# A change to a kernel

A Trainium2 kernel in raw Bass. Each change is traced through the code before it is run; then its result is given, and at the end why.

## The inputs

From the reference program:

~~~python
kernel_name = 'mk_flamingo_gated_d2_seqx_r8_1a248c'
~~~

The reference program's inputs, by name, type and shape:

~~~text
x: float32 [64, 128, 128]
ctx_1024: float32 [64, 77, 128]
g_xattn: float32 [2]
g_ffn: float32 [2]
L0_xattn_gamma: float32 [128]
L0_xattn_beta: float32 [128]
L0_xattn_Wq: float32 [128, 512]
L0_xattn_Wkv: float32 [128, 1024]
L0_xattn_Wout: float32 [512, 128]
L0_ffn_Wg: float32 [128, 16]
L0_ffn_bg: float32 [16]
L0_ffn_bias: float32 [16]
L0_ffn_W1: float32 [16, 128, 256]
L0_ffn_b1: float32 [16, 256]
L0_ffn_W2: float32 [16, 256, 128]
L0_ffn_b2: float32 [16, 128]
L1_xattn_Wq: float32 [128, 128]
L1_xattn_bq: float32 [128]
L1_xattn_Wk: float32 [128, 128]
L1_xattn_bk: float32 [128]
L1_xattn_Wv: float32 [128, 128]
L1_xattn_bv: float32 [128]
L1_xattn_Wo: float32 [128, 128]
L1_xattn_bo: float32 [128]
L1_ffn_kernel: bfloat16 [128, 128]
L1_ffn_input_scale: float32 [1]
L1_ffn_kernel_scale: float32 [1]
L1_ffn_bias: bfloat16 [128]
~~~

## The kernel

This version passes the check below. Parts that the changes do not touch are left out, as marked.

~~~python
import concourse.bass as bass
from concourse import mybir
from contextlib import ExitStack
F32 = mybir.dt.float32
BF16 = mybir.dt.bfloat16
I32 = mybir.dt.int32
ALU = mybir.AluOpType
ACT = mybir.ActivationFunctionType
X = mybir.AxisListType.X
P = 128
class Step:
    def __init__(self, value, place, count, turn=None, per_turn=2):
        self.value, self.place, self.count, self.turn, self.per_turn = value, place, count, turn, per_turn
    def at(self, lag):
        if isinstance(self.value, int):
            b = self.value - lag
            return b if 0 <= b < self.count else None
        return self.value - lag
    def par(self, lag):
        return (self.place - lag) % 2
    def ring(self, lag, size):
        return (self.place - lag) % size
    def seen(self, lag, now=0):
        n = self.value - lag + now
        return min(max(n, 0), self.count) if isinstance(n, int) else n
def run_steps(engine, count, first, last, peeled, body, per_turn=2):
    if peeled:
        for t in range(first, last):
            body(Step(t, t % per_turn, count))
    else:
        assert first % per_turn == 0 and last % per_turn == 0
        with engine.Fori(first // per_turn, last // per_turn) as turn:
            for p in range(per_turn):
                body(Step(turn * per_turn + p, p, count, turn, per_turn))
def wait_free(engine, sem, value):
    if isinstance(value, int) and value <= 0:
        return
    engine.wait_ge(sem, value)
class Experts:
    def __init__(self, engine, table):
        self.engine, self.table, self.words = engine, table, {}
    def of(self, t, lag):
        if isinstance(t.value, int):
            word, k = divmod(t.at(lag), 4)
            key = word
        else:
            group, k = divmod(t.place - lag, 4)
            word = t.turn * (t.per_turn // 4) + group
            key = ("turn", group)
            if t.place == 0:
                self.words = {}
        if key not in self.words:
            self.words[key] = self.engine.value_load(self.table[0:1, bass.ds(word, 1)], min_val=0, max_val=0xFFFF)
        return (self.words[key] >> (4 * k)) & 15
def wait_edge(engine, t, sem, value):
    if isinstance(t.value, int):
        wait_free(engine, sem, value)
def flamingo_two_layers(nc, a, out, xs_dram, ys_dram):
    NB, N, D = a["x"].shape
    J = a["ctxT"].shape[2]
    H0 = 8
    DH0 = a["WqT"].shape[0]
    HD0 = H0 * DH0
    H1, DH1 = 16, D // 16
    NE, EH = a["b1"].shape
    EPS = 1e-5
    NCH = 2
    CB = NB // NCH
    NT = (2 * CB * N + NE * (P - 1)) // P
    GT = 4
    NT += -NT % (4 * GT)
    NG_B = NT // GT
    HB0 = H0 // 2
    VW1 = DH1 + 1
    GH = 4
    NG = H1 // GH
    HH = H1 // 2
    KEYS = P // GH
    NKB = J // KEYS
    JR = J - NKB * KEYS
    RR = 2 * JR * GH
    NP = NG // 2
    assert NKB == 2 and RR <= P
    SETUP_STEPS = 23
    KT_AT = (NKB + 1) * D
    LOOP0 = 8
    LAST_LAG_A, LAST_LAG_B, LAST_LAG_C = 7, 6, 11
    LOOPB = 32
    LOOPC = 16
    TURN = 8
    ROUTE0 = CB + LAST_LAG_A
    ROUTE0 += -ROUTE0 % TURN
    ctx = ExitStack()
    with ctx:
        def sb(name, shape, dt=F32):
            return ctx.enter_context(nc.sbuf_tensor(name, shape, dt))
        def sem(name):
            return ctx.enter_context(nc.semaphore(name))
        XR = sb("residual", [P, NB, D])
        XN = sb("moe_in", [P, NB, D])
        W1s = sb("w1", [P, NE, EH])
        W2s = sb("w2", [P, NE, 2, D])
        b1s = sb("b1_rows", [P, NE, EH])
        b2s = sb("b2_rows", [P, NE, D])
        LG = sb("logits", [P, NB, NE])
        WT = [sb(f"gate_w{k}", [P, NB]) for k in range(2)]
        POS = [sb(f"slot{k}", [P, NB], I32) for k in range(2)]
        ETI = sb("tile_experts", [1, NCH * NT // 4], I32)
        ident = sb("ident", [P, P])
        identb = sb("identb", [P, P], BF16)
        ltri = sb("before", [P, P], BF16)
# ... lines 112 to 144 left out
        ZR, ZP = NT * P // CB, P // 2
        zt = sb("zeros", [ZP, ZR // ZP * D])
        PS = ctx.enter_context(nc.psum_tensor("PS", [P, 8, 512], F32))
        AW = 14700
        arena = sb("arena", [P, AW])
        class Carver:
            def __init__(self):
                self.at = 0
            def __call__(self, width, parts=P):
                v = arena[0:parts, self.at:self.at + width]
                self.at += width
                assert self.at <= AW, self.at
                return v
# ... lines 158 to 168 left out
        KA = [ca(H0 * 2 * J) for _ in range(2)]
# ... lines 170 to 190 left out
        rtM = ca(NE * CB // 2).bitcast(BF16)
        rti = ca(NE).bitcast(I32)
        cb = Carver()
        cb.at = after_scatter
        xsb = [cb(GT * D).rearrange("p (k d) -> p k d", d=D) for _ in range(2)]
        xsT = [cb(D) for _ in range(2)]
        hb = [cb(EH) for _ in range(2)]
        hT = [cb(EH) for _ in range(2)]
        yb = [cb(GT * D).rearrange("p (k d) -> p k d", d=D) for _ in range(2)]
        cc = Carver()
        S1 = cc(H1 * J)
        P1 = [cc(H1 * J) for _ in range(2)]
        PT1 = cc((NG * NKB + NP) * P)
# ... lines 204 to 236 left out
        cs.at = after_a
# ... lines 238 to 242 left out
        names = """w_loaded w1_loaded moe_loaded ms consts mask_made
            t0_mm t0_cp tanh_made kq_step bv_mm lb_made xs_zeroed0 xs_zeroed1
            x_loaded ctx_loaded stats1 agg1 rst1 rs1_made xn1_made xT1_mm xT1_cp KA_mm KA_cp V0_mm V0_cp S0_mm mx0_made
            S0_sub exp0 sm0_made rd0_made P0_made PT0_mm PT0_cp OT0_mm OT0_cp Y0_mm x1_made
            stats2 agg2 rst2 rs2_made xn2_made XN_kept xT2_mm xT2_cp lg_mm lg_made
            ro pick ro_e ro_cnt ro_et ro_done ro_exp idx_made scat_made0 scat_made1
            xs_loaded0 xs_loaded1 xsT_mm xsT_cp h_mm h_made hT_mm hT_cp y_mm y_made ys_stored0 ys_stored1
            gi_made gy_made0 gy_made1 ctxc_loaded ctxr_made u_made x2_made x2b_made stats3 agg3 rst3 rs3_made xn3_made xT3_mm xT3_cp
            QT_mm QT_cp KT_mm KB_made V1_mm V1_cp S1_mm mx1_made S1_sub exp1
            PT1_mm PT1_cp O1_mm rd1_made O1_cp OT1_mm OT1_cp Y1_mm x3_made stats4 agg4 rst4 rs4_made xb4_made
            m4_made c4_made t4_made q4_made n4_made xq4_made xqT_mm xqT_cp y4_mm y4_made y4b_made ob_made out_stored0 out_stored1""".split()
        s = {n: sem(n) for n in names}
        block = ctx.enter_context(nc.Block())
        xs_flat = [xs_dram[c] for c in range(NCH)]
        ys_flat = [ys_dram[c] for c in range(NCH)]
        x_rows = a["x"].rearrange("b n d -> (b n) d")
        out_rows = out.rearrange("b n d -> (b n) d")
        w1_rows = a["W1"].rearrange("e d h -> (e d) h")
        w2_rows = a["W2"].rearrange("e h d -> (e h) d")
        ctx_rows = a["ctxT"].rearrange("b d j -> (b d) j")
        def apart(engine):
            engine.nop(nofuse=True)
        def row(ap, parts=P):
            return ap.rearrange("(o n) -> o n", o=1).to_broadcast([parts, ap.shape[0]])
        def col(ap):
            return ap.rearrange("(n o) -> n o", o=1)
        def route_spans():
            return [(0, LOOP0, True), (LOOP0, ROUTE0, False), None,
                    (ROUTE0, ROUTE0 + TURN, True), (ROUTE0 + TURN, NB, False),
                    (NB, NB + LAST_LAG_A, True)]
        def spans(count, lead, lag):
            return [(0, lead, True), (lead, count, False), (count, count + lag, True)]
        def c_spans():
            return [(0, LOOPC, True), (LOOPC, CB, False), (CB, NB, False), (NB, NB + LAST_LAG_C, True)]
# ... lines 277 to 286 left out
        def _(sp):
            def load_x(b):
                wait_free(sp, s["x_loaded"], b * 16)
                sp.dma_start(XR[:, bass.ds(b, 1), :].rearrange("p o d -> p (o d)"),
                             x_rows[bass.ds(b * N, N), :]).then_inc(s["x_loaded"], 16)
            def load_ctx_pair(k, p):
                wait_free(sp, s["ctx_loaded"], k * 16)
                apart(sp)
                wait_free(sp, s["V0_mm"], 2 * k - 2)
                sp.dma_start(ctxa[p].rearrange("p (i j) -> p i j", i=2),
                             ctx_rows[bass.ds(k * 2 * D, 2 * D), :].rearrange("(i p) j -> p i j", i=2)).then_inc(s["ctx_loaded"], 16)
            def load_ctx(b, dst, loaded, free):
                wait_free(sp, s[loaded], b * 16)
                apart(sp)
                wait_free(sp, s[free], b - 1)
                sp.dma_start(dst, ctx_rows[bass.ds(b * D, D), :]).then_inc(s[loaded], 16)
# ... lines 303 to 308 left out
            def clear(c, b):
                sp.dma_start(xs_flat[c][bass.ds(b * ZR, ZR), :].rearrange("(p r) d -> p (r d)", p=ZP),
                             zt[:, :]).then_inc(s[f"xs_zeroed{c}"], 16)
# ... lines 312 to 324 left out
            with sp.Fori(CB // 4, NB // 4) as turn:
                for p in range(4):
                    if p % 2 == 0:
                        load_ctx_pair(turn * 2 + p // 2, p // 2)
                    load_x(turn * 4 + p)
                    clear(1, turn * 4 + (p - CB))
                    e = turn * 2 + (p // 2 - CB // 2)
                    if p % 2 == 0:
                        sp.dma_start(W1s[:, bass.ds(e, 1), :].rearrange("p o h -> p (o h)"),
                                     w1_rows[bass.ds(e * D, D), :]).then_inc(s["moe_loaded"], 16)
                        sp.dma_start(W2s[:, bass.ds(e, 1), :, :].rearrange("p o c d -> p (o c) d"),
                                     w2_rows[bass.ds(e * EH, EH), :].rearrange("(c p) d -> p c d", p=P)).then_inc(s["moe_loaded"], 16)
                    else:
                        sp.dma_start(b1s[:, bass.ds(e, 1), :].rearrange("p o h -> p (o h)"),
                                     a["b1"][bass.ds(e, 1), :].to_broadcast([P, EH])).then_inc(s["moe_loaded"], 16)
                        sp.dma_start(b2s[:, bass.ds(e, 1), :].rearrange("p o h -> p (o h)"),
                                     a["b2"][bass.ds(e, 1), :].to_broadcast([P, D])).then_inc(s["moe_loaded"], 16)
            def scattered(c):
                sp.wait_ge(s[f"xs_zeroed{c}"], 16 * CB)
                for p in range(2):
                    sp.wait_ge(s[f"scat_made{p}"], 16 * CB * (c + 1))
            def load_group(c, g, p):
                wait_free(sp, s[f"xs_loaded{p}"], (g - p) * 8)
                apart(sp)
                wait_free(sp, s["xsT_mm"], (g - 1) * GT)
                sp.dma_start(xsb[p], xs_flat[c][bass.ds((g - c * NG_B) * (GT * P), GT * P), :].rearrange(
                    "(k p) d -> p k d", p=P)).then_inc(s[f"xs_loaded{p}"], 16)
            def store_group(c, g, p):
                sp.wait_ge(s["y_made"], g * GT + GT)
                apart(sp)
                wait_free(sp, s[f"ys_stored{p}"], (g - p) * 8)
                sp.dma_start(ys_flat[c][bass.ds((g - c * NG_B) * (GT * P), GT * P), :].rearrange("(k p) d -> p k d", p=P),
                             yb[p]).then_inc(s[f"ys_stored{p}"], 16)
            for c in range(NCH):
                scattered(c)
                for g in range(c * NG_B, c * NG_B + 4):
                    load_group(c, g, g % 2)
                    if g >= 2:
                        store_group((g - 2) // NG_B, g - 2, g % 2)
                with sp.Fori(c * NG_B // 2 + 2, (c + 1) * NG_B // 2) as turn:
                    for p in range(2):
                        load_group(c, turn * 2 + p, p)
                        store_group(c, turn * 2 + (p - 2), p)
            for g in range(NCH * NG_B - 2, NCH * NG_B):
                store_group(NCH - 1, g, g % 2)
            sp.wait_ge(s["lg_made"], NB)
            load_ctx(0, ctxc[0], "ctxc_loaded", "V1_mm")
            load_ctx(1, ctxc[1], "ctxc_loaded", "V1_mm")
            def store_out(b, p):
                sp.wait_ge(s["ob_made"], b + 1)
                wait_free(sp, s[f"out_stored{p}"], (b - p) * 8)
                sp.dma_start(out_rows[bass.ds(b * N, N), :], ob[p]).then_inc(s[f"out_stored{p}"], 16)
# ... lines 377 to 387 left out
        def _(pool):
            g = nc.gpsimd
            g.memset(ident[:, :], 0.0).then_inc(s["ms"], 1)
            g.memset(identb[:, :], 0.0).then_inc(s["ms"], 1)
            g.memset(ltri[:, :], 0.0).then_inc(s["ms"], 1)
# ... lines 393 to 419 left out
            def rstd(mv, rs, agg, mid, made, b, scale, shift, last_use):
                pool.wait_ge(s[agg], b + 1)
                wait_free(pool, s[last_use], b - 1)
                apart(pool)
                g.tensor_scalar(rs[:, 0:1], mv[:, 1:2], scale, shift, ALU.mult, ALU.add).then_inc(s[mid], 1)
                pool.wait_ge(s[mid], b + 1)
                g.tensor_tensor(rs[:, 1:2], rs[:, 0:1], mhalf[:, :], ALU.pow).then_inc(s[made], 1)
            def scatter(c, b, p):
                bb = b + c * CB
                wait_free(pool, s[f"scat_made{p}"], (bb - p) * 16)
                g.tensor_copy(scat[p], XN[:, bass.ds(bb, 1), :].rearrange("q o d -> q (o d)")).then_inc(s["idx_made"], 1)
                for k in range(2):
                    g.tensor_copy(si[2 * p + k], POS[k][:, bass.ds(bb, 1)]).then_inc(s["idx_made"], 1)
                pool.wait_ge(s["idx_made"], bb * 3 + 3)
                apart(pool)
                for k in range(2):
                    g.indirect_dma_start(out=xs_flat[c][:, :], out_offset=bass.IndirectOffsetOnAxis(ap=si[2 * p + k], axis=0),
                                         in_=scat[p], in_offset=None).then_inc(s[f"scat_made{p}"], 16)
# ... lines 438 to 452 left out
            for span in route_spans():
                if span is None:
                    pool.wait_ge(s["ro_done"], 1)
                    pool.wait_ge(s["xs_zeroed0"], 16 * CB)
                    continue
                first, last, peeled = span
                def step(t):
                    step_a(t)
                    if first >= ROUTE0:
                        v = t.value - ROUTE0
                        scatter(0, v, t.par(ROUTE0))
                run_steps(pool, NB, first, last, peeled, step, TURN)
            for b in range(NB + LAST_LAG_A - ROUTE0, CB):
                scatter(0, b, b % 2)
            pool.wait_ge(s["ro_done"], 2)
            pool.wait_ge(s["xs_zeroed1"], 16 * CB)
            pool.wait_ge(s["XN_kept"], NB)
# ... lines 470 to 477 left out
            def gather(b, p, c):
                wait_free(pool, s["x2_made"], b - 1)
                for k in range(2):
                    g.tensor_copy(gi[k][p], POS[k][:, bass.ds(b, 1)]).then_inc(s["gi_made"], 1)
                pool.wait_ge(s["gi_made"], b * 2 + 2)
                apart(pool)
                for k in range(2):
                    g.indirect_dma_start(out=gy[k][p], out_offset=None, in_=ys_flat[c][:, :],
                                         in_offset=bass.IndirectOffsetOnAxis(ap=gi[k][p], axis=0)).then_inc(s[f"gy_made{p}"], 16)
            def step_c(t):
                if (b := t.at(2)) is not None:
# ... lines 489 to 517 left out
            for first, last, peeled in c_spans():
                if first in (0, CB):
                    for p in range(2):
                        pool.wait_ge(s[f"ys_stored{p}"], (NCH if first else 1) * NG_B // 2 * 16)
                def step(t):
                    t.chunk = 0 if first < CB else 1
                    step_c(t)
                run_steps(pool, NB, first, last, peeled, step, TURN)
        @block.scalar
        def _(act):
            A = nc.scalar
            def cp(o, i, done):
                A.activation(o, i, ACT.Copy).then_inc(s[done], 1)
# ... lines 531 to 567 left out
            def route(c):
                act.wait_ge(s["ro_e"], c + 1)
                A.activation(rt["e"], rt["s"], ACT.Exp).then_inc(s["ro_exp"], 1)
            for span in route_spans():
                if span is None:
                    route(0)
                else:
                    run_steps(act, NB, *span, step_a, TURN)
            route(1)
            def step_b(t):
                if (b := t.at(4)) is not None:
                    p = t.par(4)
                    act.wait_ge(s["hT_mm"], b + 1)
                    wait_edge(act, t, s["y_mm"], b - 1)
                    A.activation(hT[p], PS[:, 4 + p, 0:EH], ACT.Relu).then_inc(s["hT_cp"], 1)
                if (b := t.at(0)) is not None:
                    act.wait_ge(s["xsT_mm"], b + 1)
                    wait_edge(act, t, s["h_mm"], b - 1)
                    cp(xsT[t.par(0)], PS[:, t.par(0), 0:D], "xsT_cp")
            for span in spans(NCH * NT, LOOPB, LAST_LAG_B):
                run_steps(act, NCH * NT, *span, step_b, LOOPB)
            act.wait_ge(s["w1_loaded"], 16 * len(loads1))
            act.wait_ge(s["ms"], 11)
            def step_c(t):
                def take_p(b, k):
                    width = 2 * NKB * P
                    act.wait_ge(s["PT1_mm"], 3 * b + k + 1)
                    if k < NP:
                        cp(PT1[:, k * width:(k + 1) * width], PS[:, 4 + k, 0:width], "PT1_cp")
                    else:
                        cp(PT1[0:RR, NP * width:], PS[0:RR, 6, 0:NP * P], "PT1_cp")
                def take_exp(b, p, i):
                    half = slice(i * HH * J, (i + 1) * HH * J)
                    act.wait_ge(s["S1_sub"], 2 * b + i + 1)
                    src = S1[:, half].rearrange("q (g w) -> q g w", g=2)
                    whole, n = NKB * P, 2 * NKB * P
                    A.activation(P1[p][:, half][:, 0:n].rearrange("q (g w) -> q g w", g=2), src[:, :, 0:whole],
                                 ACT.Exp, scale=DH1 ** -0.5).then_inc(s["exp1"], 1)
                    A.activation(P1[p][:, half][:, n:].rearrange("q (g w) -> q g w", g=2), src[:, :, whole:],
                                 ACT.Exp, scale=DH1 ** -0.5).then_inc(s["exp1"], 1)
# ... lines 608 to 625 left out
                if (b := t.at(3)) is not None:
                    act.wait_ge(s["QT_mm"], b + 1)
                    wait_free(act, s["S1_mm"], 2 * (b - 1))
                    for q in range(NG):
                        strip = slice(32 * q, 32 * q + 32)
                        A.activation(QT1[t.par(3)][strip, q * D:(q + 1) * D], PS[strip, 6, 0:D], ACT.Identity,
                                     bias=bq1[strip, 0:1]).then_inc(s["QT_cp"], 1)
                if (b := t.at(4)) is not None:
                    take_exp(b, t.par(4), 1)
# ... lines 635 to 649 left out
        def _(dve):
            V = nc.vector
            chain = {"kq_step": 0, "ro": 0}
            def link(ins, name):
                chain[name] += 1
                ins.then_inc(s[name], 1)
                dve.wait_ge(s[name], chain[name])
            def res(b):
                return XR[:, bass.ds(b, 1), :].rearrange("q o d -> q (o d)")
# ... lines 659 to 662 left out
            def stats(src, st, mv, sname, aname, b, last_use):
                wait_free(dve, s[aname], b)
                apart(dve)
                V.bn_stats(st, src).then_inc(s[sname], 1)
                dve.wait_ge(s[sname], b + 1)
                wait_free(dve, s[last_use], b - 1)
                apart(dve)
                V.bn_aggr(mv, st).then_inc(s[aname], 1)
            def normed(o, src, mv, rs, done):
                V.tensor_scalar(o, src, mv[:, 0:1], rs[:, 1:2], ALU.subtract, ALU.mult).then_inc(s[done], 1)
# ... lines 673 to 730 left out
                def then(ins, i):
                    ins.then_inc(s["pick"], 1)
                    dve.wait_ge(s["pick"], n + i)
# ... lines 734 to 746 left out
            def route(c):
                lo = c * CB
                eq = LG[:, lo:lo + CB, :]
                dve.wait_ge(s["pick"], 3 * (lo + CB))
                V.tensor_tensor(rt["s"], rt["v1"], rt["v0"], ALU.subtract).then_inc(s["ro_e"], 1)
                dve.wait_ge(s["ro_cnt"], c + 1)
                link(V.tensor_tensor_scan(rt["cum"], nfirst[:, :, :].rearrange("q e b -> q (e b)"), PS[:, 1, :],
                                          0.0, ALU.mult, ALU.add), "ro")
                link(V.tensor_scalar(rti, eb(rt["cum"])[:, :, CB - 1], float(P - 1), None, ALU.add), "ro")
                link(V.tensor_scalar(rti, rti, -P, None, ALU.bitwise_and), "ro")
                link(V.tensor_copy(rt["pad"], rti), "ro")
                link(V.tensor_tensor_scan(rt["inc"], one16, rt["pad"], 0.0, ALU.mult, ALU.add), "ro")
                link(V.tensor_tensor(rt["base"], rt["inc"], rt["pad"], ALU.subtract), "ro")
                link(V.tensor_scalar(rt["le"], rt["inc"], tau[:, 0:1], None, ALU.is_le), "ro")
                link(V.tensor_reduce(rt["et"], rt["le"], X, ALU.add), "ro")
                V.tensor_scalar(rt["et"], rt["et"], float(NE - 1), None, ALU.min).then_inc(s["ro_et"], 1)
                link(V.tensor_tensor(rt["pos"], rt["cum"], PS[:, 0, :], ALU.add), "ro")
                link(V.tensor_tensor(eb(rt["pos"]), eb(rt["pos"]),
                                     rt["base"].rearrange("q (e o) -> q e o", o=1).to_broadcast([P, NE, CB]), ALU.add), "ro")
                for k in range(2):
                    link(V.tensor_tensor(eq, be(rt[f"oh{k}"]), rt["pos"].rearrange("q (e b) -> q b e", e=NE),
                                         ALU.mult), "ro")
                    link(V.tensor_reduce(rt["m"], eq, X, ALU.add), "ro")
                    link(V.tensor_copy(POS[k][:, lo:lo + CB], rt["m"]), "ro")
                dve.wait_ge(s["ro_exp"], c + 1)
                link(V.tensor_scalar(rt["s"], rt["e"], 1.0, None, ALU.add), "ro")
                link(V.reciprocal(rt["s"], rt["s"]), "ro")
                link(V.tensor_scalar(WT[0][:, lo:lo + CB], rt["s"], tg[:, 2:3], None, ALU.mult), "ro")
                link(V.tensor_tensor(WT[1][:, lo:lo + CB], WT[0][:, lo:lo + CB], rt["e"], ALU.mult), "ro")
                dve.wait_ge(s["ro_et"], 2 * c + 2)
                e4 = PS[0:1, 2, 0:P].rearrange("o (w k) -> o w k", k=4)
                link(V.tensor_copy(rt["pk"][0:1, :].rearrange("o (w k) -> o w k", k=4), e4), "ro")
                pk = rt["pk"][0:1, :].rearrange("o (w h k) -> o (w h) k", h=2, k=2)
                pairs = rt["pk2"][0:1, :]
                link(V.scalar_tensor_tensor(pairs, pk[:, :, 1], 16.0, pk[:, :, 0], ALU.mult, ALU.add), "ro")
                pq = pairs.rearrange("o (w h) -> o w h", h=2)
                words = NT // 4
                V.scalar_tensor_tensor(ETI[:, c * words:(c + 1) * words], pq[:, 0:words, 1], 256.0, pq[:, 0:words, 0],
                                       ALU.mult, ALU.add).then_inc(s["ro_done"], 1)
            for span in route_spans():
                if span is None:
# ... lines 788 to 792 left out
                def step(t):
                    t.chunk = 0 if first < ROUTE0 else 1
                    step_a(t)
# ... lines 796 to 819 left out
            link(V.tensor_scalar(ksc, ksc, FP8_LEAST, FP8_ROUND, ALU.max, ALU.mult), "kq_step")
            link(V.tensor_tensor(ksq, ksz, ksc, ALU.add), "kq_step")
            link(V.tensor_tensor(ksq, ksq, ksc, ALU.subtract), "kq_step")
            link(V.tensor_scalar(ksz, ksz, FP8_TOP, 0.0, ALU.mult, ALU.mult), "kq_step")
            link(V.tensor_tensor(kq[:, :], ksq, ksz, ALU.add), "kq_step")
            assert chain["kq_step"] == SETUP_STEPS
            dve.wait_ge(s["moe_loaded"], 4 * 16 * NE)
            dve.wait_ge(s["ro_done"], NCH)
            experts = Experts(dve, ETI)
            def step_b(t):
                if (b := t.at(6)) is not None:
                    p = t.par(6)
                    e = experts.of(t, 6)
                    dve.wait_ge(s["y_mm"], b + 1)
                    k = t.ring(6, 2 * GT)
                    if k % GT == 0:
                        wait_free(dve, s[f"ys_stored{k // GT}"], (b - k) * 2)
                        apart(dve)
                    V.tensor_tensor(yb[k // GT][:, k % GT, :], PS[:, 6 + p, 0:D],
                                    b2s[:, bass.ds(e, 1), :].rearrange("q o h -> q (o h)"), ALU.add).then_inc(s["y_made"], 1)
                if (b := t.at(2)) is not None:
                    p = t.par(2)
                    e = experts.of(t, 2)
                    dve.wait_ge(s["h_mm"], b + 1)
                    wait_edge(dve, t, s["hT_mm"], b - 1)
                    V.tensor_tensor(hb[p], PS[:, 2 + p, 0:EH],
                                    b1s[:, bass.ds(e, 1), :].rearrange("q o h -> q (o h)"), ALU.add).then_inc(s["h_made"], 1)
            for span in spans(NCH * NT, LOOPB, LAST_LAG_B):
                run_steps(dve, NCH * NT, *span, step_b, LOOPB)
            def gather_stats(src, st, sname, aname, b):
                wait_free(dve, s[aname], b)
                apart(dve)
                V.bn_stats(st, src).then_inc(s[sname], 1)
            def join_stats(st, mv, sname, aname, b, last_use):
                dve.wait_ge(s[sname], b + 1)
                wait_free(dve, s[last_use], b - 1)
                apart(dve)
                V.bn_aggr(mv, st).then_inc(s[aname], 1)
            def step_c(t):
                gh = NG // 2
                def largest(i):
                    if (b := t.at(4)) is not None:
                        sv = PS[:, gh * i:gh * (i + 1), 0:GH * J].rearrange("q g (j h) -> q g h j", j=J)
                        dve.wait_ge(s["S1_mm"], 2 * b + i + 1)
                        wait_free(dve, s["S1_sub"], 2 * b + i - 1)
                        V.tensor_reduce(mx1[:, HH * i:HH * (i + 1)].rearrange("q (g h) -> q g h", g=gh), sv, X,
                                        ALU.max).then_inc(s["mx1_made"], 1)
                def less_largest(i):
                    if (b := t.at(4)) is not None:
                        sv = PS[:, gh * i:gh * (i + 1), 0:GH * J].rearrange("q g (j h) -> q g j h", j=J)
                        dve.wait_ge(s["mx1_made"], 2 * b + i + 1)
                        wait_free(dve, s["exp1"], 2 * (2 * b + i - 1))
                        V.tensor_tensor(S1[:, HH * J * i:HH * J * (i + 1)].rearrange("q (g j h) -> q g j h", g=gh, j=J), sv,
                                        mx1[:, HH * i:HH * (i + 1)].rearrange("q (g o h) -> q g o h", g=gh, o=1).to_broadcast(
                                            [P, gh, J, GH]), ALU.subtract).then_inc(s["S1_sub"], 1)
# ... lines 875 to 974 left out
        def _(pe):
            T = nc.tensor
            def mm(o, l, r, start=True, stop=True):
                return T.matmul(o, l, r, start=start, stop=stop)
            pe.wait_ge(s["w_loaded"], 16 * len(loads))
# ... lines 980 to 985 left out
            def step_a(t):
# ... lines 987 to 996 left out
                if (b := t.at(7)) is not None:
                    p = t.par(7)
                    pe.wait_ge(s["xn2_made"], b + 1)
                    wait_free(pe, s["lg_made"], b)
                    T.transpose(PS[:, 5, 0:D], xn2[p], ident[:, :]).then_inc(s["xT2_mm"], 1)
                if (b := t.at(2)) is not None:
                    p = t.par(2)
                    wait_edge(pe, t, s["xT1_cp"], b + 1)
                    pe.wait_ge(s["KA_cp"], b + 2 - t.ring(2, 2))
                    wait_free(pe, s["S0_sub"], b)
                    keys = KA[t.ring(2, 4) // 2].rearrange("p (h i j) -> p h i j", h=H0, i=2)
# ... lines 1008 to 1020 left out
                def keys_through(bank):
                    if (b := t.at(0)) is not None:
                        half = t.ring(0, 2)
                        if bank == 0:
                            if half == 0:
                                pe.wait_ge(s["ctx_loaded"], b * 8 + 16)
                            wait_free(pe, s["KA_cp"], b)
                        for h in range(2 * bank, 2 * bank + 2):
                            last = mm(PS[:, 6 + bank, (h % 2) * 2 * J:(h % 2 + 1) * 2 * J],
                                      T0[:, half * (H0 // 2) + h, :], ctxa[t.ring(0, 4) // 2])
                        if bank == 1:
                            last.then_inc(s["KA_mm"], 1)
                keys_through(0)
                if (b := t.at(2)) is not None:
                    i = t.ring(2, 2)
                    wait_edge(pe, t, s["V0_cp"], b)
                    wait_edge(pe, t, s["PT0_cp"], 2 * t.seen(4, 1))
                    mm(PS[0:J, 2, :], ctxa[t.ring(2, 4) // 2][:, i * J:(i + 1) * J], wv0[:, :]).then_inc(s["V0_mm"], 1)
                keys_through(1)
                if (b := t.at(1)) is not None:
# ... lines 1041 to 1043 left out
                    wait_edge(pe, t, s["PT0_cp"], 2 * t.seen(4, 1))
                    T.transpose(PS[:, 3, 0:D], xn1[p], ident[:, :]).then_inc(s["xT1_mm"], 1)
                if (b := t.at(7)) is not None:
                    p = t.par(7)
                    pe.wait_ge(s["xT2_cp"], b + 1)
                    mm(PS[:, 5, D:D + NE], xT2[p], wgs[:, :]).then_inc(s["lg_mm"], 1)
                if (b := t.at(4)) is not None:
                    p = t.par(4)
# ... lines 1052 to 1056 left out
            def route(c):
                pe.wait_ge(s["pick"], 3 * CB * (c + 1))
                pe.wait_ge(s["S0_sub"], ROUTE0 - 2 if c == 0 else NB)
                pe.wait_ge(s["V0_cp"], ROUTE0 - 2 if c == 0 else NB)
                pe.wait_ge(s["PT0_cp"], 2 * (ROUTE0 - 4 if c == 0 else NB))
                mm(PS[:, 0, :], ltri[:, :], rtM)
                mm(PS[:, 1, :], onesb[:, :], rtM).then_inc(s["ro_cnt"], 1)
                pe.wait_ge(s["ro_et"], 2 * c + 1)
                mm(PS[0:1, 2, 0:P], rt["et"], ident[:, :]).then_inc(s["ro_et"], 1)
                pe.wait_ge(s["ro_done"], c + 1)
            for span in route_spans():
                if span is None:
# ... lines 1069 to 1072 left out
            pe.wait_ge(s["w1_loaded"], 16 * len(loads1))
            pe.wait_ge(s["kq_step"], 1)
            pe.wait_ge(s["xT1_cp"], NB)
            pe.wait_ge(s["PT0_cp"], 2 * NB)
            mm(PS[:, 3, 0:D], bv1b[:, :], wo1[:, :]).then_inc(s["bv_mm"], 1)
            pe.wait_ge(s["kq_step"], 2)
            pe.wait_ge(s["moe_loaded"], 4 * 16 * NE)
            for last in ("OT0_cp", "KA_cp", "xT1_cp", "V0_cp", "x1_made", "xT2_cp", "lg_made"):
                pe.wait_ge(s[last], NB)
            experts = Experts(pe, ETI)
            def step_b(t):
                if (b := t.at(6)) is not None:
                    p = t.par(6)
                    e = experts.of(t, 6)
                    pe.wait_ge(s["hT_cp"], b + 1)
                    wait_free(pe, s["y_made"], b - 1)
                    for q in range(2):
                        last = mm(PS[:, 6 + p, 0:D], hT[p][:, q * P:(q + 1) * P],
                                  W2s[:, bass.ds(e, 1), q, :].rearrange("q o d -> q (o d)"), start=(q == 0), stop=(q == 1))
                    last.then_inc(s["y_mm"], 1)
                if (b := t.at(4)) is not None:
                    p = t.par(4)
                    pe.wait_ge(s["h_made"], b + 1)
                    wait_edge(pe, t, s["hT_cp"], b - 1)
                    for q in range(2):
                        last = T.transpose(PS[:, 4 + p, q * P:(q + 1) * P], hb[p][:, q * P:(q + 1) * P], ident[:, :])
                    last.then_inc(s["hT_mm"], 1)
                if (b := t.at(2)) is not None:
                    p = t.par(2)
                    e = experts.of(t, 2)
                    pe.wait_ge(s["xsT_cp"], b + 1)
                    wait_edge(pe, t, s["h_made"], b - 1)
                    mm(PS[:, 2 + p, 0:EH], xsT[p], W1s[:, bass.ds(e, 1), :].rearrange("q o h -> q (o h)")).then_inc(s["h_mm"], 1)
                if (b := t.at(0)) is not None:
                    p = t.par(0)
                    k = t.ring(0, 2 * GT)
                    if k % GT == 0:
                        pe.wait_ge(s[f"xs_loaded{k // GT}"], (b - k) * 2 + 16)
                    wait_edge(pe, t, s["xsT_cp"], b - 1)
                    T.transpose(PS[:, p, 0:D], xsb[k // GT][:, k % GT, :], ident[:, :]).then_inc(s["xsT_mm"], 1)
            for span in spans(NCH * NT, LOOPB, LAST_LAG_B):
                run_steps(pe, NCH * NT, *span, step_b, LOOPB)
            pe.wait_ge(s["y_made"], NCH * NT)
            pe.wait_ge(s["ms"], 11)
            pe.wait_ge(s["kq_step"], SETUP_STEPS)
            pe.wait_ge(s["w1_loaded"], 16 * len(loads1))
            def step_c(t):
                def scores(q):
                    if (b := t.at(4)) is not None:
                        p = t.par(4)
                        if q == 0:
                            pe.wait_ge(s["QT_cp"], NG * b + NG)
                            pe.wait_ge(s["KB_made"], b + 1)
                        if q % 2 == 0:
                            wait_edge(pe, t, s["S1_sub"], 2 * b + q // 2 - 1)
                        ins = mm(PS[:, q, 0:GH * J], QT1[p][:, q * D:(q + 1) * D], KB1[p])
                        if q % 2 == 1:
                            ins.then_inc(s["S1_mm"], 1)
                def transpose_whole(k):
                    if (b := t.at(5)) is not None:
                        if k == 0:
                            pe.wait_ge(s["exp1"], 4 * b + 2)
                        else:
                            wait_edge(pe, t, s["exp1"], 4 * b + 4)
                        for i in range(2 * NKB):
                            at = k * HH * J + i * P
                            last = T.transpose(PS[:, 4 + k, i * P:(i + 1) * P], P1[t.par(5)][:, at:at + P], ident[:, :])
                        last.then_inc(s["PT1_mm"], 1)
                def transpose_shared():
                    if (b := t.at(5)) is not None:
                        for k in range(NP):
                            last = T.transpose(PS[0:RR, 6, k * P:(k + 1) * P],
                                               P1[t.par(5)][:, (k + 1) * HH * J - RR:(k + 1) * HH * J], ident[:, :])
                        last.then_inc(s["PT1_mm"], 1)
# ... lines 1147 to 1166 left out
                def bank5_free(now):
                    wait_edge(pe, t, s["x3_made"], t.seen(6))
                    wait_edge(pe, t, s["y4_made"], t.seen(9))
                    wait_edge(pe, t, s["KB_made"], t.seen(3, now))
                    if now:
                        wait_free(pe, s["V1_cp"], 2 * t.seen(4, 1))
                    else:
                        wait_edge(pe, t, s["V1_cp"], 2 * t.seen(4))
                def bank6_free(now):
                    wait_edge(pe, t, s["OT1_cp"], t.seen(6, now))
                    wait_edge(pe, t, s["xqT_cp"], t.seen(9, now))
# ... lines 1178 to 1185 left out
                if (b := t.at(6)) is not None:
                    pe.wait_ge(s["O1_cp"], b + 1)
                    T.transpose(PS[:, 6, 0:D], O1[t.par(6)], ident[:, :]).then_inc(s["OT1_mm"], 1)
                if (b := t.at(9)) is not None:
                    pe.wait_ge(s["xq4_made"], b + 1)
# ... lines 1191 to 1201 left out
                if (b := t.at(4)) is not None:
# ... lines 1203 to 1205 left out
                    for c in range(NKB):
                        mm(PS[:, 5, c * D:(c + 1) * D], cx[:, c * P:(c + 1) * P], wv1[:, :])
                    mm(PS[0:RR, 5, NKB * D:(NKB + 1) * D], cx[:, NKB * P:NKB * P + RR], wv1[:, :]).then_inc(s["V1_mm"], 1)
                if (b := t.at(3)) is not None:
                    pe.wait_ge(s["ctxc_loaded"], b * 16 + 16)
                    mm(PS[:, 5, KT_AT:KT_AT + J], wk1[:, :], ctxc[t.par(3)]).then_inc(s["KT_mm"], 1)
                scores(2)
                if t.at(5) is not None:
# ... lines 1214 to 1219 left out
                if (b := t.at(3)) is not None:
                    wait_edge(pe, t, s["xT3_cp"], b + 1)
                    wait_free(pe, s["PT1_cp"], 3 * t.seen(5, 1))
                    bank6_free(1)
                    mm(PS[:, 6, 0:D], wq1[:, :], xT3[t.par(3)]).then_inc(s["QT_mm"], 1)
                attend(1)
                attend(2)
# ... lines 1227 to 1229 left out
                if (b := t.at(6)) is not None:
                    wait_edge(pe, t, s["OT1_cp"], b + 1)
                    mm(PS[:, 5, 0:D], OT1[t.par(6)], wo1[:, :]).then_inc(s["Y1_mm"], 1)
                if (b := t.at(9)) is not None:
                    wait_edge(pe, t, s["xqT_cp"], b + 1)
                    mm(PS[:, 5, D:2 * D], xqT4[t.par(9)], kq[:, :]).then_inc(s["y4_mm"], 1)
                if (b := t.at(2)) is not None:
                    pe.wait_ge(s["xn3_made"], b + 1)
# ... lines 1238 to 1240 left out
                    wait_edge(pe, t, s["xT3_cp"], b)
                    T.transpose(PS[:, 6, 0:D], xn3[t.par(2)], ident[:, :]).then_inc(s["xT3_mm"], 1)
            for span in c_spans():
                run_steps(pe, NB, *span, step_c, TURN)
EXP_BITS = 0x7F800000
FP8_LEAST = 2.0 ** -6
FP8_ROUND = 1.5 * 2.0 ** 20
FP8_TOP = 3.4028234e38 / 464.5
_INS = {"x": "x", "g_xattn": "g_xattn", "g_ffn": "g_ffn", "gamma": "L0_xattn_gamma", "beta": "L0_xattn_beta",
        "Wout": "L0_xattn_Wout", "Wg": "L0_ffn_Wg", "bg": "L0_ffn_bg", "bias": "L0_ffn_bias",
        "W1": "L0_ffn_W1", "b1": "L0_ffn_b1", "W2": "L0_ffn_W2", "b2": "L0_ffn_b2",
        "Wq1": "L1_xattn_Wq", "bq1": "L1_xattn_bq", "Wk1": "L1_xattn_Wk", "bk1": "L1_xattn_bk",
        "Wv1": "L1_xattn_Wv", "bv1": "L1_xattn_bv", "Wo1": "L1_xattn_Wo", "bo1": "L1_xattn_bo",
        "kernel": "L1_ffn_kernel", "input_scale": "L1_ffn_input_scale", "kernel_scale": "L1_ffn_kernel_scale",
        "ffn_bias": "L1_ffn_bias"}
def kernel(**inputs):
    import numpy as np
    import concourse.bacc as bacc
    from concourse.bass_utils import run_bass_kernel_spmd
    data = {name: np.ascontiguousarray(inputs[full]) for name, full in _INS.items()}
    heads, dh = 8, 64
    wq, wkv = np.asarray(inputs["L0_xattn_Wq"]), np.asarray(inputs["L0_xattn_Wkv"])
    d, inner = wq.shape
    data["WqT"] = np.ascontiguousarray(wq.reshape(d, heads, dh).transpose(2, 1, 0)).reshape(dh, heads * d)
    data["WkT"] = np.ascontiguousarray(wkv[:, :inner].reshape(d, heads, dh).transpose(2, 1, 0)).reshape(dh, heads * d)
    data["Wv"] = np.ascontiguousarray(wkv[:, inner:])
    data["ctxT"] = np.ascontiguousarray(np.asarray(inputs["ctx_1024"]).transpose(0, 2, 1))
    nc = bacc.Bacc("TRN2", target_bir_lowering=False, num_devices=1)
    aps, arrays = {}, {}
    for name, v in data.items():
        arrays[f"in_{name}"] = v
        aps[name] = nc.dram_tensor(f"in_{name}", v.shape, mybir.dt.from_np(v.dtype), kind="ExternalInput").ap()
    out = nc.dram_tensor("out", data["x"].shape, F32, kind="ExternalOutput").ap()
# ... lines 1274 to 1276 left out
    xs = [nc.dram_tensor(f"moe_rows{c}", (nt * 128, dd), F32, kind="Internal").ap() for c in range(2)]
    ys = [nc.dram_tensor(f"moe_results{c}", (nt * 128, dd), F32, kind="Internal").ap() for c in range(2)]
# ... lines 1279 to 1282 left out
~~~

## The check

Each version is built for the chip and then run in the instruction-level simulator with its race detector on. The run must end, and the outputs must be finite and agree with the reference within bounds. A version can fail by a data race, a semaphore race, a deadlock, NaN or inf, wrong values, a read of memory that it has not written, or a refusal by the build. The simulator fills memory that was never written with NaN and refuses most reads of bytes that still belong to an earlier tile.

## Change 1, to the kernel above

~~~diff
--- before.py
+++ after.py
@@ -62,7 +62,7 @@
     DH0 = a["WqT"].shape[0]
     HD0 = H0 * DH0
     H1, DH1 = 16, D // 16
-    NE, EH = a["b1"].shape
+    NE, EH = a["b2"].shape[0], a["W2"].shape[1]
     EPS = 1e-5
     NCH = 2
     CB = NB // NCH
@@ -84,7 +84,7 @@
     SETUP_STEPS = 23
     KT_AT = (NKB + 1) * D
     LOOP0 = 8
-    LAST_LAG_A, LAST_LAG_B, LAST_LAG_C = 7, 6, 11
+    LAST_LAG_A, LAST_LAG_B, LAST_LAG_C = 7, 4, 11
     LOOPB = 32
     LOOPC = 16
     TURN = 8
@@ -98,9 +98,8 @@
             return ctx.enter_context(nc.semaphore(name))
         XR = sb("residual", [P, NB, D])
         XN = sb("moe_in", [P, NB, D])
-        W1s = sb("w1", [P, NE, EH])
+        w1c = sb("w1_tile", [P, 2 * GT, EH + 2])
         W2s = sb("w2", [P, NE, 2, D])
-        b1s = sb("b1_rows", [P, NE, EH])
         b2s = sb("b2_rows", [P, NE, D])
         LG = sb("logits", [P, NB, NE])
         WT = [sb(f"gate_w{k}", [P, NB]) for k in range(2)]
@@ -194,7 +193,6 @@
         cb.at = after_scatter
         xsb = [cb(GT * D).rearrange("p (k d) -> p k d", d=D) for _ in range(2)]
         xsT = [cb(D) for _ in range(2)]
-        hb = [cb(EH) for _ in range(2)]
         hT = [cb(EH) for _ in range(2)]
         yb = [cb(GT * D).rearrange("p (k d) -> p k d", d=D) for _ in range(2)]
         cc = Carver()
@@ -246,18 +244,19 @@
             S0_sub exp0 sm0_made rd0_made P0_made PT0_mm PT0_cp OT0_mm OT0_cp Y0_mm x1_made
             stats2 agg2 rst2 rs2_made xn2_made XN_kept xT2_mm xT2_cp lg_mm lg_made
             ro pick ro_e ro_cnt ro_et ro_done ro_exp idx_made scat_made0 scat_made1
-            xs_loaded0 xs_loaded1 xsT_mm xsT_cp h_mm h_made hT_mm hT_cp y_mm y_made ys_stored0 ys_stored1
+            xs_loaded0 xs_loaded1 xsT_mm xsT_cp hT_mm hT_cp0 hT_cp1 y_mm y_made ys_stored0 ys_stored1
             gi_made gy_made0 gy_made1 ctxc_loaded ctxr_made u_made x2_made x2b_made stats3 agg3 rst3 rs3_made xn3_made xT3_mm xT3_cp
             QT_mm QT_cp KT_mm KB_made V1_mm V1_cp S1_mm mx1_made S1_sub exp1
             PT1_mm PT1_cp O1_mm rd1_made O1_cp OT1_mm OT1_cp Y1_mm x3_made stats4 agg4 rst4 rs4_made xb4_made
             m4_made c4_made t4_made q4_made n4_made xq4_made xqT_mm xqT_cp y4_mm y4_made y4b_made ob_made out_stored0 out_stored1""".split()
+        names += [f"w1_staged{k}" for k in range(2 * GT)]
         s = {n: sem(n) for n in names}
         block = ctx.enter_context(nc.Block())
         xs_flat = [xs_dram[c] for c in range(NCH)]
         ys_flat = [ys_dram[c] for c in range(NCH)]
         x_rows = a["x"].rearrange("b n d -> (b n) d")
         out_rows = out.rearrange("b n d -> (b n) d")
-        w1_rows = a["W1"].rearrange("e d h -> (e d) h")
+        w1_rows = a["W1b1"].rearrange("e d h -> (e d) h")
         w2_rows = a["W2"].rearrange("e h d -> (e h) d")
         ctx_rows = a["ctxT"].rearrange("b d j -> (b d) j")
         def apart(engine):
@@ -330,13 +329,9 @@
                     clear(1, turn * 4 + (p - CB))
                     e = turn * 2 + (p // 2 - CB // 2)
                     if p % 2 == 0:
-                        sp.dma_start(W1s[:, bass.ds(e, 1), :].rearrange("p o h -> p (o h)"),
-                                     w1_rows[bass.ds(e * D, D), :]).then_inc(s["moe_loaded"], 16)
                         sp.dma_start(W2s[:, bass.ds(e, 1), :, :].rearrange("p o c d -> p (o c) d"),
                                      w2_rows[bass.ds(e * EH, EH), :].rearrange("(c p) d -> p c d", p=P)).then_inc(s["moe_loaded"], 16)
                     else:
-                        sp.dma_start(b1s[:, bass.ds(e, 1), :].rearrange("p o h -> p (o h)"),
-                                     a["b1"][bass.ds(e, 1), :].to_broadcast([P, EH])).then_inc(s["moe_loaded"], 16)
                         sp.dma_start(b2s[:, bass.ds(e, 1), :].rearrange("p o h -> p (o h)"),
                                      a["b2"][bass.ds(e, 1), :].to_broadcast([P, D])).then_inc(s["moe_loaded"], 16)
             def scattered(c):
@@ -355,14 +350,26 @@
                 wait_free(sp, s[f"ys_stored{p}"], (g - p) * 8)
                 sp.dma_start(ys_flat[c][bass.ds((g - c * NG_B) * (GT * P), GT * P), :].rearrange("(k p) d -> p k d", p=P),
                              yb[p]).then_inc(s[f"ys_stored{p}"], 16)
+            def stage_group(g, p):
+                wait_free(sp, s["hT_cp0"], (g - 1) * GT)
+                wait_free(sp, s["hT_cp1"], (g - 1) * GT)
+                word = sp.value_load(ETI[0:1, bass.ds(g, 1)], min_val=0, max_val=0xFFFF)
+                for k in range(GT):
+                    e = (word >> (4 * k)) & 15
+                    sp.dma_start(w1c[:, p * GT + k, :], w1_rows[bass.ds(e * D, D), :]).then_inc(s[f"w1_staged{p * GT + k}"], 16)
             for c in range(NCH):
+                sp.wait_ge(s["ro_done"], c + 1)
+                stage_group(c * NG_B, 0)
                 scattered(c)
                 for g in range(c * NG_B, c * NG_B + 4):
+                    if g > c * NG_B:
+                        stage_group(g, g % 2)
                     load_group(c, g, g % 2)
                     if g >= 2:
                         store_group((g - 2) // NG_B, g - 2, g % 2)
                 with sp.Fori(c * NG_B // 2 + 2, (c + 1) * NG_B // 2) as turn:
                     for p in range(2):
+                        stage_group(turn * 2 + p, p)
                         load_group(c, turn * 2 + p, p)
                         store_group(c, turn * 2 + (p - 2), p)
             for g in range(NCH * NG_B - 2, NCH * NG_B):
@@ -575,14 +582,15 @@
                     run_steps(act, NB, *span, step_a, TURN)
             route(1)
             def step_b(t):
-                if (b := t.at(4)) is not None:
-                    p = t.par(4)
-                    act.wait_ge(s["hT_mm"], b + 1)
-                    wait_edge(act, t, s["y_mm"], b - 1)
-                    A.activation(hT[p], PS[:, 4 + p, 0:EH], ACT.Relu).then_inc(s["hT_cp"], 1)
+                if (b := t.at(2)) is not None:
+                    p = t.par(2)
+                    act.wait_ge(s["hT_mm"], 2 * b + 1)
+                    wait_free(act, s["y_mm"], b - 1)
+                    A.activation(hT[p][:, 0:P], PS[:, 2 + p, 0:P], ACT.Relu,
+                                 bias=w1c[:, t.ring(2, 2 * GT), EH:EH + 1]).then_inc(s["hT_cp0"], 1)
                 if (b := t.at(0)) is not None:
                     act.wait_ge(s["xsT_mm"], b + 1)
-                    wait_edge(act, t, s["h_mm"], b - 1)
+                    wait_free(act, s["hT_mm"], 2 * b - 2)
                     cp(xsT[t.par(0)], PS[:, t.par(0), 0:D], "xsT_cp")
             for span in spans(NCH * NT, LOOPB, LAST_LAG_B):
                 run_steps(act, NCH * NT, *span, step_b, LOOPB)
@@ -823,15 +831,15 @@
             link(V.tensor_scalar(ksz, ksz, FP8_TOP, 0.0, ALU.mult, ALU.mult), "kq_step")
             link(V.tensor_tensor(kq[:, :], ksq, ksz, ALU.add), "kq_step")
             assert chain["kq_step"] == SETUP_STEPS
-            dve.wait_ge(s["moe_loaded"], 4 * 16 * NE)
+            dve.wait_ge(s["moe_loaded"], 2 * 16 * NE)
             dve.wait_ge(s["ro_done"], NCH)
             experts = Experts(dve, ETI)
             def step_b(t):
-                if (b := t.at(6)) is not None:
-                    p = t.par(6)
-                    e = experts.of(t, 6)
+                if (b := t.at(4)) is not None:
+                    p = t.par(4)
+                    e = experts.of(t, 4)
                     dve.wait_ge(s["y_mm"], b + 1)
-                    k = t.ring(6, 2 * GT)
+                    k = t.ring(4, 2 * GT)
                     if k % GT == 0:
                         wait_free(dve, s[f"ys_stored{k // GT}"], (b - k) * 2)
                         apart(dve)
@@ -839,11 +847,10 @@
                                     b2s[:, bass.ds(e, 1), :].rearrange("q o h -> q (o h)"), ALU.add).then_inc(s["y_made"], 1)
                 if (b := t.at(2)) is not None:
                     p = t.par(2)
-                    e = experts.of(t, 2)
-                    dve.wait_ge(s["h_mm"], b + 1)
-                    wait_edge(dve, t, s["hT_mm"], b - 1)
-                    V.tensor_tensor(hb[p], PS[:, 2 + p, 0:EH],
-                                    b1s[:, bass.ds(e, 1), :].rearrange("q o h -> q (o h)"), ALU.add).then_inc(s["h_made"], 1)
+                    dve.wait_ge(s["hT_mm"], 2 * b + 2)
+                    wait_edge(dve, t, s["y_mm"], b - 1)
+                    V.tensor_scalar(hT[p][:, P:2 * P], PS[:, 4 + p, 0:P], w1c[:, t.ring(2, 2 * GT), EH + 1:EH + 2], 0.0,
+                                    ALU.add, ALU.max).then_inc(s["hT_cp1"], 1)
             for span in spans(NCH * NT, LOOPB, LAST_LAG_B):
                 run_steps(dve, NCH * NT, *span, step_b, LOOPB)
             def gather_stats(src, st, sname, aname, b):
@@ -1076,33 +1083,30 @@
             pe.wait_ge(s["PT0_cp"], 2 * NB)
             mm(PS[:, 3, 0:D], bv1b[:, :], wo1[:, :]).then_inc(s["bv_mm"], 1)
             pe.wait_ge(s["kq_step"], 2)
-            pe.wait_ge(s["moe_loaded"], 4 * 16 * NE)
+            pe.wait_ge(s["moe_loaded"], 2 * 16 * NE)
             for last in ("OT0_cp", "KA_cp", "xT1_cp", "V0_cp", "x1_made", "xT2_cp", "lg_made"):
                 pe.wait_ge(s[last], NB)
             experts = Experts(pe, ETI)
             def step_b(t):
-                if (b := t.at(6)) is not None:
-                    p = t.par(6)
-                    e = experts.of(t, 6)
-                    pe.wait_ge(s["hT_cp"], b + 1)
+                if (b := t.at(4)) is not None:
+                    p = t.par(4)
+                    e = experts.of(t, 4)
+                    pe.wait_ge(s["hT_cp0"], b + 1)
+                    pe.wait_ge(s["hT_cp1"], b + 1)
                     wait_free(pe, s["y_made"], b - 1)
                     for q in range(2):
                         last = mm(PS[:, 6 + p, 0:D], hT[p][:, q * P:(q + 1) * P],
                                   W2s[:, bass.ds(e, 1), q, :].rearrange("q o d -> q (o d)"), start=(q == 0), stop=(q == 1))
                     last.then_inc(s["y_mm"], 1)
-                if (b := t.at(4)) is not None:
-                    p = t.par(4)
-                    pe.wait_ge(s["h_made"], b + 1)
-                    wait_edge(pe, t, s["hT_cp"], b - 1)
-                    for q in range(2):
-                        last = T.transpose(PS[:, 4 + p, q * P:(q + 1) * P], hb[p][:, q * P:(q + 1) * P], ident[:, :])
-                    last.then_inc(s["hT_mm"], 1)
                 if (b := t.at(2)) is not None:
                     p = t.par(2)
-                    e = experts.of(t, 2)
+                    k = t.ring(2, 2 * GT)
                     pe.wait_ge(s["xsT_cp"], b + 1)
-                    wait_edge(pe, t, s["h_made"], b - 1)
-                    mm(PS[:, 2 + p, 0:EH], xsT[p], W1s[:, bass.ds(e, 1), :].rearrange("q o h -> q (o h)")).then_inc(s["h_mm"], 1)
+                    pe.wait_ge(s[f"w1_staged{k}"], (b - k) * 2 + 16)
+                    wait_edge(pe, t, s["hT_cp0"], b - 1)
+                    wait_edge(pe, t, s["hT_cp1"], b - 1)
+                    for q in range(2):
+                        mm(PS[:, 2 + 2 * q + p, 0:P], w1c[:, k, q * P:(q + 1) * P], xsT[p]).then_inc(s["hT_mm"], 1)
                 if (b := t.at(0)) is not None:
                     p = t.par(0)
                     k = t.ring(0, 2 * GT)
@@ -1248,7 +1252,7 @@
 FP8_TOP = 3.4028234e38 / 464.5
 _INS = {"x": "x", "g_xattn": "g_xattn", "g_ffn": "g_ffn", "gamma": "L0_xattn_gamma", "beta": "L0_xattn_beta",
         "Wout": "L0_xattn_Wout", "Wg": "L0_ffn_Wg", "bg": "L0_ffn_bg", "bias": "L0_ffn_bias",
-        "W1": "L0_ffn_W1", "b1": "L0_ffn_b1", "W2": "L0_ffn_W2", "b2": "L0_ffn_b2",
+        "W2": "L0_ffn_W2", "b2": "L0_ffn_b2",
         "Wq1": "L1_xattn_Wq", "bq1": "L1_xattn_bq", "Wk1": "L1_xattn_Wk", "bk1": "L1_xattn_bk",
         "Wv1": "L1_xattn_Wv", "bv1": "L1_xattn_bv", "Wo1": "L1_xattn_Wo", "bo1": "L1_xattn_bo",
         "kernel": "L1_ffn_kernel", "input_scale": "L1_ffn_input_scale", "kernel_scale": "L1_ffn_kernel_scale",
@@ -1263,6 +1267,9 @@
     d, inner = wq.shape
     data["WqT"] = np.ascontiguousarray(wq.reshape(d, heads, dh).transpose(2, 1, 0)).reshape(dh, heads * d)
     data["WkT"] = np.ascontiguousarray(wkv[:, :inner].reshape(d, heads, dh).transpose(2, 1, 0)).reshape(dh, heads * d)
+    w1, b1 = np.asarray(inputs["L0_ffn_W1"]), np.asarray(inputs["L0_ffn_b1"])
+    data["W1b1"] = np.ascontiguousarray(np.concatenate(
+        [w1, b1.reshape(b1.shape[0], 2, b1.shape[1] // 2).transpose(0, 2, 1)], axis=2))
     data["Wv"] = np.ascontiguousarray(wkv[:, inner:])
     data["ctxT"] = np.ascontiguousarray(np.asarray(inputs["ctx_1024"]).transpose(0, 2, 1))
     nc = bacc.Bacc("TRN2", target_bir_lowering=False, num_devices=1)
~~~

### Trace

**Step 1. The diff in order.**
- `NE, EH` come from `b2` and `W2`.
- `LAST_LAG_B` goes from 6 to 4.
- `W1s` and `b1s` go. `w1c` [P, 8, EH+2] arrives.
- `hb` leaves the arena, so `hT` and `yb` move down by 2·EH words.
- Semaphores: `h_mm`, `h_made` and `hT_cp` go; `hT_cp0`, `hT_cp1` and `w1_staged0..7` arrive.
- `w1_rows` reads `W1b1`. Two of the four expert loads go.
- SP gains `stage_group`.
- ACT applies Relu with bias from bank 2+p. DVE adds and clamps from bank 4+p. PE writes transposed h directly.
- `moe_loaded` thresholds are halved. The host packs `W1b1`.

**Step 2. Algebra and host packing.** Is the result really transposed h? `mm(PS[:, 2 + 2 * q + p, 0:P], w1c[:, k, q * P:(q + 1) * P], xsT[p])` gives lhsT.T @ rhs. That is hidden units q·128..q·128+127 on partitions and tokens in columns. The second layer uses `hT[p][:, q*P:(q+1)*P]` as lhsT against `W2s[:, e, q, :]`, loaded as `(c p) d -> p c d`, so hidden unit c·128+p matches. The bias is reshaped to (NE, 2, 128) and transposed to (NE, 128, 2). Column EH therefore holds b1[p] and column EH+1 holds b1[128+p]. ACT uses EH with q=0 and DVE uses EH+1 with q=1. The values agree.

**Step 3. Staging slots.** Group g carries tiles 4g..4g+3 and goes to slots p·4+k. PE reads slot b mod 8, so g's parity must equal p. NT is a multiple of 16, so NG_B is a multiple of 4 and each chunk starts even. The peeled groups use g % 2, and the loop uses `turn * 2 + p`. The ETI word is indexed by global g, and each chunk owns NT//4 = NG_B words, which matches DVE's write `ETI[:, c * words:(c + 1) * words]`. SP waits `ro_done` ≥ c+1 before its first read in each chunk. DVE's later write for chunk 1 touches other bytes.

**Step 4. Staging semaphore values.** PE waits `(b - k) * 2 + 16`. Tile 0: 16. Tile 8, slot 0: 32. Tile 21, slot 5: 48, the third load of that slot. Each slot is loaded once per eight tiles with +16, so this is exact. Can two loads of one slot be in flight and share a semaphore, against the Trainium skill's warning on DMA completion increments? Group g waits both `hT_cp0` and `hT_cp1` ≥ 4(g-1), the end of group g-2. Those follow `hT_mm`, which follows PE's full wait on the older load. So the older increment has landed. No overlap.

**Step 5. Overwriting w1c.** Readers of slot b%8 are PE (two matmuls), ACT (bias) and DVE (bias). `hT_cp0` covers ACT and q=0; `hT_cp1` covers DVE and q=1. Both are waited. For g=2 the value is 4, after tiles 0..3. Groups 0 and 1 write fresh slots and skip the wait. ACT and DVE do not wait on the load themselves, but `hT_mm` is incremented by a matmul issued behind the load wait.

**Step 6. PSUM banks and hT.** PE writes banks 2+p and 4+p for tile b at lag 2. In the loop `wait_edge` emits nothing; is reuse covered? At the same step lag 4 handles tile b-2 and waits `hT_cp0` and `hT_cp1` ≥ b-1, exactly the last readers. Step 40: tile 38 needs tile 36 read, and the lag 4 wait is 37. Closed. Banks 0/1: the transpose of tile b follows the lag 2 wait `xsT_cp` ≥ b-1. Bank 6+p: `y_made` ≥ b-1 stays.

Writers of `hT[p]`: ACT waits `y_mm` ≥ b-1. DVE's lag 4 wait, (b-2)+1 = b-1, precedes its write. The halves are disjoint. `xsT[p]`: ACT waits `hT_mm` ≥ 2b-2, both matmuls of tile b-2. ACT's 2b+1 proves q=0; DVE's 2b+2 proves q=1. ACT and DVE read different banks, while PE writes the other parity.

**Step 7. Deadlock from the new SP waits.** `stage_group(g)` comes before `load_group(g)` and `store_group(g-2)`. It needs tile 4(g-1)-1 activated, at step 4(g-1)+1. PE reaches that after transposing tile 4(g-1), whose group g-1 is already loaded and staged. DVE's lag 4 there handles tile 4(g-1)-3 in group g-2, whose `yb` needs the store of group g-4, issued at iteration g-2. So it proceeds. At the chunk edge `stage_group(NG_B, 0)` needs group NG_B-2 activated. Group NG_B-1 is loaded and store NG_B-4 is issued. `ro_done` ≥ 2 does not depend on SP's later work. First trips: g=2 waits 4, which needs step 5 and group 1 loaded. It is.

Within a step: PE needs `xsT_cp` of tile t-2, copied by ACT at step t-2. ACT's lag 2 needs `y_mm` ≥ t-3, which PE issues first at step t. No cycle. The last steps are count..count+3; lag 4 handles count-1 at count+3, as `LAST_LAG_B` = 4 gives.

**Step 8. Expert words at lag 4.** At place 0 of a turn, `divmod(-4, 4)` gives (-1, 0), word turn·8-1, the preceding group. The dictionary is cleared at place 0, and PE and DVE now call it at one lag only. Correct.

**Step 9. Load counts.** Even p issues W2 and odd p issues b2 for each expert, two DMAs each, so 2·16·NE is the full total. The W1 loads are gone together with their share of the wait.

**Step 10. Legality.** The bias operand is a [128,1] fp32 SBUF view. The DVE op has one PSUM tensor, one pointer scalar and an immediate, allowed by the Trainium skill's VectorE page. Matmul outputs are 128 fp32 columns in one bank. `w1c` costs 8·258·4 = 8256 bytes per partition, while two NE·EH tensors leave. The printed names total 132 semaphores, under the 256 on the core, of which some are reserved. The DMA row of 258 words matches `w1c[:, slot, :]`. The expert is masked to 0..15, inside the rows.

**Step 11. Shifted arena.** `hT` and `yb` now lie 2·EH words lower. Could they meet a phase A or C buffer with looser ordering? ACT's and DVE's hT writes follow PE matmuls behind the waits on `lg_made`, `x1_made` and `ro_done`. The other carvings at lines 204 to 242 are left out, so overlap with buffers used by the early C steps cannot be formed. The hidden host lines computing `nt` are likewise not guessed at.

**Step 12. Weighing.** No printed line leads to a fault. The riskiest new access is the DMA overwriting a `w1c` slot, closed by the two waits on `hT_cp0` and `hT_cp1` ≥ `(g - 1) * GT`. The remaining risk is the shifted arena layout. The forecast is that the version passes.

Verdict before the run: it passes the check (chance of passing: 84 in 100).

### Result

The version passed the check. It also gave the right result on a Trainium2 chip.

## Why change 1 passed

A near version deadlocked:

~~~text
DeadlockException: Deadlock detected!
simulate(): machine quiescent with 7 timeline(s) still parked — deadlock:
  Core 0: PE waits for SP, SP waits for ACT, ACT waits for PE.
  The program has branches, so an instruction said to be still to come may never run.
  Core 0: PE is stuck at I-16668 (Matmult, kernel.py:1117): xs_loaded0 (Sem160) is 160 and must be >= 176. SP I-934 (DMACopy, kernel.py:345) would add 16, but comes 21 instructions after I-876, where SP is stuck; 2 more instructions would add to it.
[cut]
~~~

From that version to this one:

~~~diff
--- before.py
+++ after.py
@@ -360,9 +360,8 @@
             for c in range(NCH):
                 sp.wait_ge(s["ro_done"], c + 1)
-                for g in range(c * NG_B, c * NG_B + 2):
-                    stage_group(g, g % 2)
+                stage_group(c * NG_B, 0)
                 scattered(c)
                 for g in range(c * NG_B, c * NG_B + 4):
-                    if g >= c * NG_B + 2:
+                    if g > c * NG_B:
                         stage_group(g, g % 2)
                     load_group(c, g, g % 2)
~~~

The easiest place to break is the chunk edge. SP must not wait there for activations that need a group it has not yet loaded.

The near version staged two groups before `scattered(c)` and `load_group`. PE stood at `xs_loaded0` 160, needing 176. In `(b - k) * 2 + 16` that gives b - k = 80, so the tile is 80, the group is 20 and NG_B is 20.

The second early call, `stage_group(21, 1)`, waits for `hT_cp0` ≥ `(g - 1) * GT` = 80, so tile 79 must be activated. PE computes tile 79 at lag 2 of step 81, after lag 0 of step 80, which needs group 20. SP loads group 20 only after that wait. This closes the printed cycle PE, SP, ACT, PE. The message names SP's parked instruction only as I-876, but it says that SP waits for ACT. ACT increments `hT_cp0`, and the first call's value of 76 can be reached with group 19 loaded, so the parked wait is this one for 80. In chunk 0 the same call waits for 0 and is harmless.

The passing version stages only `stage_group(c * NG_B, 0)` early. At 20 it waits for 76: tile 75, step 77, needing only group 19. Group 21 is staged under `if g > c * NG_B`, after group 20 is loaded. The rule comes from the code's waits and step order, and the message confirms the cycle.

The trace in hindsight. The forecast was right. Step 7 decided it. It places the activation of tile 4(g-1)-1 at step 4(g-1)+1, after the transpose of tile 4(g-1), which is in group g-1. At the edge it finds "Group NG_B-1 is loaded". With NG_B = 20 that is a wait for 76 with group 19 loaded, which holds. Step 11 left the arena overlap open because carving lines are left out, and it did not guess at `nt`. The pass shows no fault there in the checked run, and the chip run gave the right result. The overlap itself remains underivable from the printed lines.

To carry over. When a DMA queue gains a prefetch gated on consumer progress, find at each chunk edge the last tile its wait requires and the consumer's step at that tile's lag. Then check that every input load needed up to that step is issued before the wait.
